# Graph network layer stack: edge counts, channel softmax, linear products, attention, normalisation

A Trainium2 kernel in raw Bass, and a series of changes to it. Each change is traced through the code, then its result is given.

Each phase is one or more `nc.Block`s in which the engines run their own streams and are ordered only by semaphores. In `count_edges` the vector engine fills one-hot tiles `hot_dst[:, k]` and `hot_src[:, k]`, the tensor engine multiplies them into PSUM, and the scalar engine copies each finished block into `count`; `hot_ready` and `hot_free` hand the two one-hot buffers back and forth. In the second block of `channel_softmax` a tile of `count` goes through `countf`, PSUM transposes and `count_t`, is multiplied by `hi` and `lo`, and reaches `x` by way of `sums`. There gpsimd seeds five semaphores with one, and the waits on them are written one higher to match. In `attention` the vector engine builds `logit[:, r]` for unit u, with two buffers in rotation, before the exponentials, transposes and sums follow.

## The inputs

The reference program's inputs, by name, type and shape:

~~~text
x: float32 [1250, 768]
src: int32 [21250]
dst: int32 [21250]
L0_gnn_t: float32 []
L0_gnn_W1: float32 [768, 1536]
L0_gnn_b1: float32 [1536]
L0_gnn_bn_gamma: float32 [1536]
L0_gnn_bn_beta: float32 [1536]
L0_gnn_bn_mean: float32 [1536]
L0_gnn_bn_var: float32 [1536]
L0_gnn_W2: float32 [1536, 768]
L0_gnn_b2: float32 [768]
L1_gnn_W1: float32 [768, 2048]
L1_gnn_a1_src: float32 [4, 512]
L1_gnn_a1_dst: float32 [4, 512]
L1_gnn_b1: float32 [2048]
L1_gnn_W2: float32 [2048, 768]
L1_gnn_a2_src: float32 [1, 768]
L1_gnn_a2_dst: float32 [1, 768]
L1_gnn_b2: float32 [768]
L2_gnn_norm_g: float32 [768]
L2_gnn_norm_b: float32 [768]
L2_gnn_W1: float32 [768, 768]
L2_gnn_a_src1: float32 [4, 192]
L2_gnn_a_dst1: float32 [4, 192]
L2_gnn_b1: float32 [768]
L2_gnn_W2: float32 [768, 192]
L2_gnn_a_src2: float32 [2, 96]
L2_gnn_a_dst2: float32 [2, 96]
L2_gnn_b2: float32 [192]
L2_gnn_Wu: float32 [960, 768]
L2_gnn_bu: float32 [768]
L3_gnn_W1: float32 [1024, 768]
L3_gnn_att_src1: float32 [8, 128]
L3_gnn_att_dst1: float32 [8, 128]
L3_gnn_b1: float32 [1024]
L3_gnn_W2: float32 [768, 1024]
L3_gnn_att_src2: float32 [1, 768]
L3_gnn_att_dst2: float32 [1, 768]
L3_gnn_b2: float32 [768]
~~~

## The kernel

This version passes the check below. Parts that the changes do not touch are left out, as marked.

~~~python
from contextlib import ExitStack
import concourse.bass as bass
from concourse import mybir
ALU = mybir.AluOpType
ACT = mybir.ActivationFunctionType
AX = mybir.AxisListType
F32 = mybir.dt.float32
F32R = mybir.dt.float32r
F16 = mybir.dt.float16
I32 = mybir.dt.int32
U16 = mybir.dt.uint16
P = 128
BANK = 512
NO_EDGE = -1.0e30
LN_EPS = 1e-5
EPS_MSG = 1e-7
W_SCALE = 64.0
def kernel_body(nc: bass.Bass, ins, out: bass.AP):
    x_d, src_d, dst_d = ins["x"], ins["src"], ins["dst"]
    N, D = x_d.shape
    E = src_d.shape[0]
    T = -(-N // P)
    assert T % 2 == 0
    NP = T * P
    LAST = N - (T - 1) * P
    CHUNKS = [(a, min(a + BANK, NP)) for a in range(0, NP, BANK)]
    HALF = NP // 2
    HB = HALF // P
    root = ExitStack()
    with root:
        ps = root.enter_context(nc.psum_tensor("ps", [P, 8 * BANK], F32))
        def bank(b, width):
            return ps[:, b * BANK:b * BANK + width]
        def sb(ctx, name, shape, dt):
            return ctx.enter_context(nc.sbuf_tensor(name, shape, dt))
        in_use = []
        def sem(name):
            in_use.append(nc.alloc_semaphore(name))
            return in_use[-1]
# ... lines 40 to 47 left out
        x_spill = nc.dram_tensor("x_spill", (NP, D), F32, kind="Internal").ap().rearrange("(t p) c -> p t c", p=P)
        logc_d = nc.dram_tensor("logc_d", (NP, NP), F32, kind="Internal").ap().rearrange("(t p) s -> p t s", p=P)
        logc_diag_d = nc.dram_tensor("logc_diag_d", (P, T, P), F32, kind="Internal").ap()
        src_rows_d = nc.dram_tensor("src_rows_d", (16, NP), F32, kind="Internal").ap()
        def count_edges(count):
            R, REM = divmod(E, P)
            G = -(-(R + 1) // P)
            PAIRS = -(-(R + 1) // 2)
            FULL = R - (G - 1) * P
            FAR = 1000.0
            assert REM and G == 2 and PAIRS < FAR
            with ExitStack() as ctx:
# ... lines 60 to 76 left out
                dve, pe_pre = sem("g_dve"), sem("g_pe_pre")
                hot_ready, hot_free = sem("g_hot_ready"), sem("g_hot_free")
                block_done, block_saved = sem("g_block_done"), sem("g_block_saved")
                N_CONST = 11
                with nc.Block() as block:
                    @block.gpsimd
                    def _(pool):
                        pool.memset(edges[:, 0], NP - 1).then_inc(consts, 1)
                        pool.memset(edges[:, 1], -1).then_inc(consts, 1)
                        pool.memset(ident[:], 0.0).then_inc(consts, 1)
                        pool.memset(ones[:], 1.0).then_inc(consts, 1)
                        pool.memset(zeros[:], 0.0).then_inc(consts, 1)
                        pool.iota(iota[:], [[1, NP]], base=0, channel_multiplier=0,
                                  allow_small_or_imprecise_dtypes=True).then_inc(consts, 1)
                        pool.iota(pair_no[:], [[1, PAIRS]], base=0, channel_multiplier=0,
                                  allow_small_or_imprecise_dtypes=True).then_inc(consts, 1)
                        pool.iota(block_ends[:], [[P, 2]], base=0, channel_multiplier=P,
                                  allow_small_or_imprecise_dtypes=True).then_inc(consts, 1)
                        pool.sem_inc(hot_free, 2)
                        pool.wait_ge(consts, 4)
                        pool.affine_select(out=ident[:], in_=ident[:], compare_op=ALU.not_equal, fill=1.0, base=0,
                                           pattern=[[-1, P]], channel_multiplier=1).then_inc(consts, 1)
                        pool.affine_select(out=before[:], in_=ones[0:T, 0:T], compare_op=ALU.is_gt, fill=0.0, base=0,
                                           pattern=[[1, T]], channel_multiplier=-1).then_inc(consts, 2)
                    @block.sync
                    def _(sp):
                        sp.wait_ge(consts, 2)
                        for k, a in ((0, dst_d), (1, src_d)):
                            first = (G - 1) * P * P
                            sp.dma_start(edges[:, k, 0, :],
                                         a[0:first].rearrange("(t e) -> t e", e=P)).then_inc(loaded, 16)
                            sp.dma_start(edges[0:FULL, k, 1, :],
                                         a[first:R * P].rearrange("(t e) -> t e", e=P)).then_inc(loaded, 16)
                            sp.dma_start(edges[FULL:FULL + 1, k, 1, 0:REM],
                                         a[R * P:E].rearrange("(t e) -> t e", e=REM)).then_inc(loaded, 16)
                    @block.vector
                    def _(v):
# ... lines 114 to 139 left out
                        step(v.scalar_tensor_tensor(out=holds[:, 0], in0=holds[:, 1], scalar=-FAR, in1=pair_no[:],
                                                    op0=ALU.mult, op1=ALU.add))
                        step(v.tensor_reduce(span[:, 0:1], holds[:, 0], AX.X, ALU.min))
                        step(v.scalar_tensor_tensor(out=holds[:, 2], in0=pair_no[:], scalar=1.0, in1=holds[:, 1],
                                                    op0=ALU.add, op1=ALU.mult))
                        step(v.tensor_reduce(span[:, 1:2], holds[:, 2], AX.X, ALU.max))
                        step(v.tensor_scalar(span[:, 0:1], span[:, 0:1], FAR, float(PAIRS - 1), ALU.add, ALU.min))
                        step(v.tensor_scalar(span[:, 2:3], span[:, 1:2], span[:, 0:1], 1.0, ALU.subtract, ALU.max))
                        v.wait_ge(pe_pre, 3)
                        step(v.tensor_copy(table[:], bank(2, 3 * T)[0:1, :]))
                        with v.Fori(0, T) as b:
                            first = v.value_load(table[0:1, bass.ds(b, 1)], min_val=0, max_val=PAIRS - 1)
                            pairs = v.value_load(table[0:1, bass.ds(b + T, 1)], min_val=1, max_val=PAIRS)
                            past = v.value_load(table[0:1, bass.ds(b + 2 * T, 1)], min_val=0, max_val=T * PAIRS)
                            with v.Fori(0, pairs) as j:
                                t = ((first + j) * 2).with_bounds(min_val=0, max_val=2 * PAIRS - 2)
                                for k in range(2):
                                    v.wait_ge(hot_free, (past + j) * 2 + (k + 1))
                                    v.tensor_scalar(hot_dst[:, k], iota[:, bass.ds(b * P, P)],
                                                    edge_cols[:, bass.ds(t + k, 1)], None, ALU.is_equal)
                                    v.tensor_scalar(hot_src[:, k], iota[:], edge_cols[:, bass.ds(t + (k + G * P), 1)],
                                                    None, ALU.is_equal).then_inc(hot_ready, 1)
                    @block.tensor
                    def _(pe):
                        pe.wait_ge(consts, N_CONST)
                        pe.wait_ge(dve, 1)
                        flat = edges_f[:].rearrange("p a g e -> p (a g e)")
                        for k in range(2 * G):
                            mm = pe.transpose(bank(0, BANK)[:, k * P:(k + 1) * P], flat[:, k * P:(k + 1) * P], ident[:])
                        mm.then_inc(pe_pre, 1)
                        pe.wait_ge(dve, 3 + 2 * G)
                        pe.matmul(bank(1, BANK)[0:T, :], ones[:, 0:T], diag[:], start=True,
                                  stop=True).then_inc(pe_pre, 1)
                        pe.wait_ge(dve, 14 + 2 * G)
                        rows = bank(2, 3 * T)
# ... lines 175 to 179 left out
                        with pe.Fori(0, T // 2) as b2:
                            for r in range(2):
                                b = b2 * 2 + r
                                base = 4 * r
                                pairs = pe.value_load(table[0:1, bass.ds(b + T, 1)], min_val=1, max_val=PAIRS)
                                past = pe.value_load(table[0:1, bass.ds(b + 2 * T, 1)], min_val=0, max_val=T * PAIRS)
                                pe.wait_ge(block_saved, b + 1)
                                for a, z in CHUNKS:
                                    pe.matmul(ps[:, base * BANK + a:base * BANK + z], zeros[:], iota[:, a:z],
                                              start=True, stop=False, skip_group_check=True)
                                with pe.Fori(0, pairs) as j:
                                    for k in range(2):
                                        pe.wait_ge(hot_ready, (past + j) * 2 + (k + 1))
                                        for a, z in CHUNKS:
                                            mm = pe.matmul(ps[:, base * BANK + a:base * BANK + z], hot_dst[:, k],
                                                           hot_src[:, k, a:z], start=False, stop=False,
                                                           skip_group_check=True)
                                        mm.then_inc(hot_free, 1)
                                for a, z in CHUNKS:
                                    mm = pe.matmul(ps[:, base * BANK + a:base * BANK + z], zeros[:], iota[:, a:z],
# ... lines 200 to 202 left out
                    def _(act):
                        act.sem_inc(block_saved, 2)
                        with act.Fori(0, T // 2) as b2:
                            for r in range(2):
                                b = b2 * 2 + r
                                act.wait_ge(block_done, b + 1)
                                act.activation(count[:, bass.ds(b, 1)].rearrange("p o s -> p (o s)"),
                                               ps[:, 4 * r * BANK:4 * r * BANK + NP], ACT.Copy).then_inc(block_saved, 1)
        def log_counts(count):
            WIDTH = NP + P
            with ExitStack() as ctx:
# ... lines 214 to 217 left out
                taken, looped = sem("c_taken"), sem("c_looped")
                clipped, logged, summed = sem("c_clipped"), sem("c_logged"), sem("c_summed")
                stored = [sem("c_stored0"), sem("c_stored1")]
                with nc.Block() as block:
                    @block.gpsimd
                    def _(pool):
                        for i in range(T):
                            r = i % 2
                            if i >= 2:
                                pool.wait_ge(clipped, 2 * i - 2)
                            pool.tensor_copy(counts[:, r, 0:NP], count[:, i]).then_inc(taken, 1)
                            pool.tensor_copy(counts[:, r, NP:WIDTH], count[:, i, i * P:(i + 1) * P]).then_inc(taken, 1)
                            pool.wait_ge(taken, 2 * i + 1)
                            own = counts[:, r, i * P:(i + 1) * P]
                            pool.tensor_tensor(own, own, ident[:], ALU.add).then_inc(looped, 1)
                    @block.vector
                    def _(v):
                        def clip(i):
                            r = i % 2
                            v.wait_ge(looped, i + 1)
                            v.wait_ge(taken, 2 * i + 2)
                            v.tensor_scalar(atleast[:, r], counts[:, r], 1.0, None, ALU.max).then_inc(clipped, 1)
                            v.tensor_scalar(missing[:, r], counts[:, r], 0.0, NO_EDGE, ALU.is_equal,
                                            ALU.mult).then_inc(clipped, 1)
                        clip(0)
                        for i in range(T):
                            if i + 1 < T:
                                clip(i + 1)
                            v.wait_ge(clipped, 2 * i + 2)
                            v.wait_ge(logged, i + 1)
                            v.tensor_tensor(missing[:, i % 2], missing[:, i % 2], logs[:, i % 2],
                                            ALU.add).then_inc(summed, 1)
                            v.wait_ge(stored[i % 2], 32 * (i // 2 + 1))
                    @block.scalar
                    def _(act):
                        for i in range(T):
                            act.wait_ge(clipped, 2 * i + 1)
                            if i >= 2:
                                act.wait_ge(summed, i - 1)
                            act.activation(logs[:, i % 2], atleast[:, i % 2], ACT.Ln).then_inc(logged, 1)
                    @block.sync
                    def _(sp):
                        for i in range(T):
                            sp.wait_ge(summed, i + 1)
                            sp.dma_start(logc_d[:, i], missing[:, i % 2, 0:NP]).then_inc(stored[i % 2], 16)
                            sp.dma_start(logc_diag_d[:, i], missing[:, i % 2, NP:WIDTH]).then_inc(stored[i % 2], 16)
        def channel_softmax(x, count, t_d):
            WIDE = 2 * D
            wide_chunks = [(a, min(a + BANK, WIDE)) for a in range(0, WIDE, BANK)]
            OUT0 = 4
            with ExitStack() as ctx:
# ... lines 269 to 281 left out
                with nc.Block() as block:
                    @block.gpsimd
                    def _(pool):
                        pool.memset(x[:, T - 1], 0.0).then_inc(zeroed, 1)
                    @block.sync
                    def _(sp):
                        sp.dma_start(x[:, 0:T - 1], x_d[0:(T - 1) * P, :].rearrange("(t p) c -> p t c", p=P)
                                     ).then_inc(x_in, 16)
                        sp.wait_ge(zeroed, 1)
                        sp.dma_start(x[0:LAST, T - 1], x_d[(T - 1) * P:N, :]).then_inc(x_in, 16)
                        sp.dma_start(tcol[:], over_partitions(t_d)).then_inc(t_in, 16)
# ... lines 293 to 317 left out
                    def _(pe):
                        pe.wait_ge(dve, 3 * T + 1)
                        pe.transpose(bank(0, P)[0:1, :], peak[:, T:T + 1], ident[:]).then_inc(pe_pre, 1)
                        pe.wait_ge(dve, 3 * T + 2)
                        pe.matmul(bank(1, 1), ones[0:1, :], peak_row[:, 0:1], start=True, stop=True).then_inc(pe_pre, 1)
                    @block.scalar
                    def _(act):
                        for i in range(T):
                            act.wait_ge(dve, 3 * T + 3 + 2 * i + 1)
                            if i:
                                act.wait_ge(los, i)
                            act.activation(both[:, 0:D], msg[:], ACT.Exp, bias=peak[:, T + 1:T + 2],
                                           scale=tcol[:]).then_inc(exps, 1)
                            act.wait_ge(dve, 3 * T + 3 + 2 * i + 2)
                            act.activation(hi[:, i], both[:], ACT.Copy).then_inc(his, 1)
                copied, turned, turned_free = sem("m_copied"), sem("m_turned"), sem("m_turned_free")
                count_in, summed, saved, added = sem("m_count_in"), sem("m_summed"), sem("m_saved"), sem("m_added")
                chain = sem("m_chain")
                with nc.Block() as block:
                    @block.gpsimd
                    def _(pool):
                        for buffer in (turned, count_in, saved, summed, added):
                            pool.sem_inc(buffer, 1)
                        with pool.Fori(0, T) as i:
                            pool.wait_ge(turned, i * 2 + 1)
                            pool.tensor_copy(countf[:, 0:NP], count[:, bass.ds(i, 1)].rearrange("p o s -> p (o s)")
                                             ).then_inc(copied, 1)
                    @block.tensor
                    def _(pe):
                        with pe.Fori(0, T) as i:
                            pe.wait_ge(copied, i + 1)
                            pe.wait_ge(count_in, i * 2 + 1)
                            for g in range(2):
                                for k in range(HB):
                                    mm = pe.transpose(ps[:, 2 * g * BANK + k * P:2 * g * BANK + (k + 1) * P],
                                                      countf[:, (g * HB + k) * P:(g * HB + k + 1) * P], ident[:])
                                mm.then_inc(turned, 1)
                            pe.wait_ge(count_in, i * 2 + 3)
                            pe.wait_ge(saved, i + 1)
                            for a, z in wide_chunks:
                                for k in range(T):
                                    for h, half in enumerate((hi, lo)):
                                        mm = pe.matmul(ps[:, OUT0 * BANK + a:OUT0 * BANK + z], count_t[:, k],
                                                       half[:, k, a:z], start=(k == 0 and h == 0),
                                                       stop=(k == T - 1 and h == 1))
                            mm.then_inc(summed, 1)
                    @block.scalar
                    def _(act):
                        with act.Fori(0, T) as i:
                            act.wait_ge(summed, i + 1)
                            for g in range(2):
                                act.wait_ge(turned, i * 2 + (g + 2))
                                act.activation(count_t[:, g * HB:(g + 1) * HB].rearrange("p k s -> p (k s)"),
                                               ps[:, 2 * g * BANK:2 * g * BANK + HALF], ACT.Copy).then_inc(count_in, 1)
                            act.wait_ge(summed, i + 2)
                            act.wait_ge(added, i + 1)
                            act.activation(sums[:], ps[:, OUT0 * BANK:OUT0 * BANK + WIDE], ACT.Copy).then_inc(saved, 1)
                    @block.vector
                    def _(v):
                        with v.Fori(0, T) as i:
                            v.wait_ge(saved, i + 2)
                            v.tensor_scalar(sums[:, 0:D], sums[:, 0:D], 1e-37, None, ALU.max).then_inc(chain, 1)
                            v.wait_ge(chain, i * 3 + 1)
                            v.reciprocal(sums[:, 0:D], sums[:, 0:D]).then_inc(chain, 1)
                            v.wait_ge(chain, i * 3 + 2)
                            v.tensor_tensor(sums[:, D:WIDE], sums[:, D:WIDE], sums[:, 0:D], ALU.mult).then_inc(chain, 1)
                            v.wait_ge(chain, i * 3 + 3)
                            xi = x[:, bass.ds(i, 1)].rearrange("p o c -> p (o c)")
                            v.tensor_tensor(xi, xi, sums[:, D:WIDE], ALU.add).then_inc(added, 1)
        def in_pairs(eng, body, first, last):
            n = first
            if n % 2:
                body(n, 1)
                n += 1
            pairs = (last - n) // 2
            if pairs > 0:
                with eng.Fori(0, pairs) as q:
                    body(q * 2 + n, 0)
# ... lines 396 to 399 left out
        def tile_of(t, i):
            return t[:, bass.ds(i, 1)].rearrange("p o c -> p (o c)")
        def linear(name, pieces, K, w_d, F, *, out_hi=None, out_lo=None, finish=None, rows=(), turned_w=False,
# ... lines 403 to 405 left out
            KT = len(blocks)
            GROUP = 8
            groups = [range(g, min(g + GROUP, KT)) for g in range(0, KT, GROUP)]
            NG = len(groups)
            assert NG <= 2
            chunks = [(a, min(a + BANK, F)) for a in range(0, F, BANK)]
            NC = len(chunks) + bool(heads)
            RING = 4 if NC % 2 == 0 else 2
            OUT0 = 4
            S = 2 * heads
            C = F // heads if heads else 0
            with ExitStack() as ctx:
# ... lines 418 to 445 left out
                    def _(sp):
                        if turned_w:
                            sp.dma_start(w_nat[:], w_d.rearrange("(t p) k -> p t k", p=P)).then_inc(w_loaded[0], 16)
                        else:
                            for k, (a, z) in enumerate(blocks):
                                if k >= 2:
                                    sp.wait_ge(w_split, k - 1)
                                sp.dma_start(w_in[0:z - a, k % 2], w_d[a:z, :]).then_inc(w_loaded[k % 2], 16)
                    @block.gpsimd
                    def _(pool):
                        n = 0
                        if heads:
                            for j in range(2):
                                pool.dma_start(att_row[:, j], over_partitions(att[j].rearrange("h c -> (h c)"))
                                               ).then_inc(rows_in, 16)
                                n += 16
                        for to, ap in rows:
                            pool.dma_start(to, over_partitions(ap)).then_inc(rows_in, 16)
                            n += 16
                        if n:
                            pool.wait_ge(rows_in, n)
                    @block.tensor
                    def _(pe):
                        if turned_w:
                            pe.wait_ge(w_loaded[0], 16)
                            for k in range(KT):
                                if k >= 2:
                                    pe.wait_ge(w_split, k - 1)
                                for f in range(F // P):
                                    mm = pe.transpose(raw(k)[:, f * P:(f + 1) * P], w_nat[:, f, k * P:(k + 1) * P],
                                                      ident[:])
                                mm.then_inc(w_turned, 1)
# ... lines 478 to 483 left out
                    def _(act):
                        for k, (a, z) in enumerate(blocks):
                            weights_in(act, k)
                            act.activation(w_hi[0:z - a, k], raw(k), ACT.Copy, scale=W_SCALE).then_inc(w_high, 1)
# ... lines 488 to 518 left out
                else:
                    xt_hi = sb(ctx, f"{name}_xt_hi", [P, 2, KT, P], F16)
                    xt_lo = sb(ctx, f"{name}_xt_lo", [P, 2, KT, P], F16)
                staged, turned, slot_free = sem(f"{name}_staged"), sem(f"{name}_turned"), sem(f"{name}_slot_free")
                xt_high, summed = sem(f"{name}_xt_high"), sem(f"{name}_summed")
                out_high, out_free = sem(f"{name}_out_high"), sem(f"{name}_out_free")
                below, expd, seen = sem(f"{name}_below"), sem(f"{name}_expd"), sem(f"{name}_seen")
                SLOTS = 2
                def slot(r, g):
# ... lines 528 to 531 left out
                    whole = [k for k in ks if blocks[k][1] - blocks[k][0] == P]
                    runs = [(P, whole[0], whole[-1] + 1)] if whole else []
                    runs += [(blocks[k][1] - blocks[k][0], k, k + 1) for k in ks if k not in whole]
                    for n, ka, kz in runs:
                        at = slot(r, g) + (ka - ks[0]) * P
                        yield n, ka, kz, ps[0:n, at:at + (kz - ka) * P]
                def stage_is_free(eng, i):
                    eng.wait_ge(slot_free, i * NG + (SLOTS - NG))
                NPC = len(pieces(0))
                with nc.Block() as block:
                    @block.gpsimd
                    def _(pool):
                        pool.sem_inc(slot_free, SLOTS)
                        pool.sem_inc(out_free, RING)
                        def body(i, r):
                            if elu:
                                pool.wait_ge(expd, (i + 1) * NPC)
                                pool.sem_inc(seen, 1)
                                pool.tensor_scalar(stage[:, r], stage[:, r], 1.0, -1.0, ALU.min,
                                                   ALU.add).then_inc(below, 1)
                                return
                            stage_is_free(pool, i)
                            for a, z, part in pieces(i):
                                pool.tensor_copy(stage[:, r, a:z], part).then_inc(staged, 1)
                        in_pairs(pool, body, 0, T)
                    @block.tensor
                    def _(pe):
                        def turn(i, r):
                            pe.wait_ge(staged, (i + 1) * NPC)
                            for g, ks in enumerate(groups):
                                pe.wait_ge(slot_free, i * NG + (g + 1))
                                for k in ks:
                                    a, z = blocks[k]
                                    at = slot(r, g) + (k - ks[0]) * P
                                    mm = pe.transpose(ps[0:z - a, at:at + P], stage[:, r, a:z], ident[:])
                                mm.then_inc(turned, 1)
                        def products(i, r):
                            pe.wait_ge(slot_free, i * NG + (NG + SLOTS))
                            for c in range(NC):
# ... lines 571 to 578 left out
                                for k, (ka, kz) in enumerate(blocks):
# ... lines 580 to 582 left out
                                    mm = pe.matmul(into, xt_lo[0:n, r, k], hi_w[0:n, k], start=False,
                                                   stop=(k == KT - 1))
                                mm.then_inc(summed, 1)
                        turn(0, 0)
                        def body(i, r):
                            turn(i + 1, 1 - r)
                            products(i, r)
# ... lines 590 to 592 left out
                    def _(act):
# ... lines 594 to 598 left out
                        def high(i, r):
                            if not isinstance(i, int) or i >= 2:
                                act.wait_ge(summed, (i - 1) * NC)
                            for g, ks in enumerate(groups):
                                act.wait_ge(turned, i * NG + (g + 1))
                                for n, ka, kz, of in turned_parts(r, g, ks):
                                    to = xt_hi[0:n, r, ka:kz].rearrange("p k n -> p (k n)")
# ... lines 606 to 610 left out
                        def outs(i, r):
                            if out_hi:
                                for c, (a, z) in enumerate(chunks):
                                    act.wait_ge(summed, i * NC + (c + 1))
                                    act.activation(out_hi(i, a, z), out_bank(r, c, z - a), ACT.Copy,
                                                   scale=1.0 / W_SCALE).then_inc(out_high, 1)
# ... lines 617 to 619 left out
                        def body(i, r):
                            high(i + 1, 1 - r)
                            outs(i, r)
                            exps(i + 2, r)
# ... lines 624 to 628 left out
                    def _(v):
# ... lines 630 to 648 left out
                        def outs(i, r):
                            for c, (a, z) in enumerate(chunks):
                                v.wait_ge(summed, i * NC + (c + 1))
                                of = out_bank(r, c, z - a)
                                if out_hi:
# ... lines 654 to 659 left out
                            if heads:
                                c = len(chunks)
                                v.wait_ge(summed, i * NC + (c + 1))
                                v.tensor_scalar(scores(i), out_bank(r, c, S).rearrange("p (e h) -> p e h", e=2),
                                                1.0 / W_SCALE, None, ALU.mult).then_inc(out_free, 1)
# ... lines 665 to 683 left out
        def attention(name, H, C, h_hi, h_lo, scores, logc, bias_d, put, *, load=None, residual=None):
            U = H * T
            ROWS = 2 * H
            acc_chunks = [(a, min(a + BANK, C)) for a in range(0, C, BANK)]
            with ExitStack() as ctx:
# ... lines 689 to 704 left out
                    def _(sp):
                        loads = load(sp, logc_in) if load else 0
                        sp.wait_ge(rows_saved, 1)
                        sp.dma_start(src_rows_d[0:H, :], src_rows[0:H]).then_inc(rows_out, 16)
                        sp.wait_ge(rows_out, 16)
                        if load:
                            sp.wait_ge(logc_in, loads)
                    @block.gpsimd
                    def _(pool):
                        pool.dma_start(bias[:], over_partitions(bias_d)).then_inc(bias_in, 16)
                        pool.wait_ge(bias_in, 16)
                    @block.tensor
                    def _(pe):
                        for i in range(T):
                            mm = pe.transpose(ps[0:ROWS, i * P:(i + 1) * P],
                                              scores[:, i].rearrange("p e h -> p (e h)"), ident[:])
                        mm.then_inc(rows_turned, 1)
                    @block.scalar
                    def _(act):
                        act.wait_ge(rows_turned, 1)
                        act.activation(src_rows, ps[0:ROWS, 0:NP], ACT.Copy).then_inc(rows_saved, 1)
                    @block.vector
                    def _(v):
                        v.tensor_scalar(d_most[:].rearrange("p h t -> p t h"), scores[:, :, 1], 0.8, None,
                                        ALU.mult).then_inc(d_scaled, 1)
                row_in = [sem(f"{name}_row_in{r}") for r in range(2)]
                row_ready = sem(f"{name}_row_ready")
                logit_up, logit_done, expd = sem(f"{name}_logit_up"), sem(f"{name}_logit_done"), sem(f"{name}_expd")
                turned, high, split = sem(f"{name}_turned"), sem(f"{name}_high"), sem(f"{name}_split")
                summed, acc_free, seen = sem(f"{name}_summed"), sem(f"{name}_acc_free"), sem(f"{name}_seen")
                inverted, biased = sem(f"{name}_inverted"), sem(f"{name}_biased")
                SETS = 2
                def acc(r, a, z):
                    return ps[:, (4 + 2 * r) * BANK + a:(4 + 2 * r) * BANK + z]
                with nc.Block() as block:
                    @block.sync
                    def _(sp):
                        for h in range(H):
                            if h >= 2:
                                sp.wait_ge(logit_up, (h - 1) * T)
                            sp.dma_start(s_row[:, h % 2], over_partitions(src_rows_d[h])).then_inc(row_in[h % 2], 16)
                    @block.gpsimd
                    def _(pool):
                        pool.sem_inc(summed, SETS)
                        pool.sem_inc(acc_free, SETS)
                        for h in range(H):
                            pool.wait_ge(row_in[h % 2], 16 * (h // 2 + 1))
                            pool.tensor_scalar(s_row_fifth[:, h % 2], s_row[:, h % 2], 0.2, None,
                                               ALU.mult).then_inc(row_ready, 1)
                            if residual is not None:
                                for i in range(T):
                                    pool.tensor_tensor(residual[:, i], residual[:, i], bias[:],
                                                       ALU.add).then_inc(biased, 1)
                    def after(h, i):
                        return (h, i + 1) if i + 1 < T else (h + 1, 0)
                    def before(h, i):
                        return (h, i - 1) if i else (h - 1, T - 1)
                    @block.vector
                    def _(v):
                        def logits(h, i):
                            u, r = h * T + i, i % 2
                            v.wait_ge(row_ready, h + 1)
                            if not isinstance(u, int) or u >= 2:
                                v.wait_ge(turned, (u - 1) * 2)
                            row = h % 2
                            v.scalar_tensor_tensor(out=logit[:, r], in0=tile_of(s_row, row),
                                                   scalar=d_most[:].rearrange("p h t -> p (h t)")[:, bass.ds(u, 1)],
                                                   in1=tile_of(s_row_fifth, row), op0=ALU.add,
                                                   op1=ALU.max).then_inc(logit_up, 1)
                            v.wait_ge(logit_up, u + 1)
                            v.sem_inc(seen, 1)
                            v.tensor_tensor_reduce(logit[:, r], logit[:, r], logc[:, i], -1.0, -NO_EDGE / 10,
                                                   ALU.add, ALU.min, peak[:, r:r + 1]).then_inc(logit_done, 1)
                        def low(h, i):
                            u, r = h * T + i, i % 2
                            for g in range(2):
                                v.wait_ge(high, u * 2 + (g + 1))
                                v.tensor_tensor(pt_lo[:, r, g * HB:(g + 1) * HB].rearrange("p k n -> p (k n)"),
                                                ps[:, 2 * g * BANK:2 * g * BANK + HALF],
                                                pt_hi[:, r, g * HB:(g + 1) * HB].rearrange("p k n -> p (k n)"),
                                                ALU.subtract).then_inc(split, 1)
                        def finish(h, i):
                            u, r = h * T + i, i % 2
                            v.wait_ge(summed, u + (1 + SETS))
                            v.tensor_scalar(inv[:, r:r + 1], denom[:, bass.ds(u, 1)], 1e-37, None,
                                            ALU.max).then_inc(inverted, 1)
                            v.wait_ge(inverted, u * 2 + 1)
                            v.reciprocal(inv[:, r:r + 1], inv[:, r:r + 1]).then_inc(inverted, 1)
# ... lines 793 to 798 left out
                            v.scalar_tensor_tensor(out=put(h, i), in0=acc(r, 0, C), scalar=inv[:, r:r + 1],
                                                   in1=other, op0=ALU.mult, op1=ALU.add).then_inc(acc_free, 1)
                        logits(0, 0)
                        logits(0, 1)
# ... lines 803 to 812 left out
                    def _(act):
# ... lines 814 to 818 left out
                        def highs(h, i):
                            u, r = h * T + i, i % 2
                            act.wait_ge(summed, u + 1)
                            for g in range(2):
                                act.wait_ge(turned, u * 2 + (g + 1))
                                act.activation(pt_hi[:, r, g * HB:(g + 1) * HB].rearrange("p k n -> p (k n)"),
                                               ps[:, 2 * g * BANK:2 * g * BANK + HALF], ACT.Copy).then_inc(high, 1)
                        def body(h, i):
                            exps(*after(h, i))
                            highs(h, i)
# ... lines 829 to 833 left out
                    def _(pe):
                        def turn(h, i):
                            u, r = h * T + i, i % 2
                            pe.wait_ge(expd, u + 1)
                            for g in range(2):
                                if not isinstance(u, int) or u > 0:
                                    pe.wait_ge(split, u * 2 + g - 1)
                                for k in range(HB):
                                    at = 2 * g * BANK + k * P
                                    mm = pe.transpose(ps[:, at:at + P],
                                                      logit[:, r, (g * HB + k) * P:(g * HB + k + 1) * P], ident[:])
                                mm.then_inc(turned, 1)
                        def sums(h, i):
                            u, r = h * T + i, i % 2
                            pe.wait_ge(split, u * 2 + 2)
                            pe.wait_ge(acc_free, u + 1)
                            for a, z in acc_chunks:
                                for k in range(T):
# ... lines 852 to 854 left out
                                    mm = pe.matmul(into, pt_lo[:, r, k], h_hi(k, h, a, z), start=False,
                                                   stop=(k == T - 1))
                            mm.then_inc(summed, 1)
                        def body(h, i):
                            turn(*after(h, i))
                            sums(h, i)
# ... lines 861 to 864 left out
        def layer_norm(name, x, to=None, affine=None, store=None):
            to = x if to is None else to
            HALF_D = D // 2
# ... lines 868 to 901 left out
                    def _(act):
                        act.wait_ge(dve, 3 * T + 1)
                        act.activation(std[:], std[:], ACT.Sqrt).then_inc(rooted, 1)
                    @block.gpsimd
                    def _(pool):
                        if affine:
                            for k in range(2):
                                pool.dma_start(rows[:, k], over_partitions(affine[k])).then_inc(rows_in, 16)
                            pool.wait_ge(rows_in, 32)
                    @block.sync
                    def _(sp):
                        if store:
                            sp.wait_ge(normed, T)
                            sp.wait_ge(stored, store(sp, stored))
# ... lines 916 to 930 left out
                    def _(pool):
                        for k, key in enumerate(("bn_var", "bn_gamma", "b1", "bn_mean", "bn_beta")):
                            pool.dma_start(bn[:, k], over_partitions(ins[f"L0_gnn_{key}"])).then_inc(bn_in, 16)
                    @block.scalar
                    def _(act):
                        act.wait_ge(bn_step, 1)
                        act.activation(bn[:, 0], bn[:, 0], ACT.Sqrt).then_inc(bn_root, 1)
                    @block.vector
                    def _(v):
                        done = [0]
                        def step(ins_):
                            done[0] += 1
                            ins_.then_inc(bn_step, 1)
                            v.wait_ge(bn_step, done[0])
                        v.wait_ge(bn_in, 5 * 16)
                        step(v.tensor_scalar(bn[:, 0], bn[:, 0], LN_EPS, None, ALU.add))
                        v.wait_ge(bn_root, 1)
                        step(v.reciprocal(bn[:, 0], bn[:, 0]))
                        step(v.tensor_tensor(bn[:, 0], bn[:, 0], bn[:, 1], ALU.mult))
                        step(v.tensor_tensor(bn[:, 2], bn[:, 2], bn[:, 3], ALU.subtract))
                        step(v.tensor_tensor(bn[:, 2], bn[:, 2], bn[:, 0], ALU.mult))
                        step(v.tensor_tensor(bn[:, 2], bn[:, 2], bn[:, 4], ALU.add))
                        step(v.tensor_scalar(bn[:, 0], bn[:, 0], 1.0 / W_SCALE, None, ALU.mult))
# ... lines 954 to 964 left out
                def _(sp):
                    sp.dma_start(x[:, 0:T - 1], x_d[0:(T - 1) * P, :].rearrange("(t p) c -> p t c", p=P)
                                 ).then_inc(again, 16)
                    sp.dma_start(x[0:LAST, T - 1], x_d[(T - 1) * P:N, :]).then_inc(again, 16)
                    sp.wait_ge(again, 32)
# ... lines 970 to 987 left out
        slots = wide.enter_context(nc.sbuf_tensor("slots", [P, H1 + 1, T, C1], F32, side="right"))
        halves = slots[:].bitcast(F16).rearrange("p h t c -> p h (t c)")
        halves = halves.rearrange("p h (e t c) -> p h e t c", e=2, t=T)
        scores1 = wide.enter_context(nc.sbuf_tensor("scores1", [P, T, 2, H1], F32, side="right"))
        HH = H1 // 2
# ... lines 993 to 1039 left out
        x = root.enter_context(nc.sbuf_tensor("x1", [P, T, D], F32, side="right"))
        logc = root.enter_context(nc.sbuf_tensor("logc", [P, T, NP], F32, side="right"))
# ... lines 1042 to 1044 left out
            def _(sp):
                sp.dma_start(x[:], x_spill).then_inc(back, 16)
                sp.wait_ge(back, 16)
# ... lines 1048 to 1054 left out
        FB = H3 * C3
# ... lines 1056 to 1114 left out
_INS = ["x", "src", "dst", "L0_gnn_t", "L0_gnn_W1", "L0_gnn_b1", "L0_gnn_bn_gamma", "L0_gnn_bn_beta",
# ... lines 1116 to 1120 left out
def kernel(**inputs):
# ... lines 1122 to 1127 left out
    for name in _INS:
# ... lines 1129 to 1132 left out
        args[name] = nc.dram_tensor(f"in_{name}_dram", a.shape, _mybir.dt.from_np(a.dtype), kind="ExternalInput").ap()
    out = nc.dram_tensor("out_dram", inputs["x"].shape, _mybir.dt.float32, kind="ExternalOutput").ap()
# ... lines 1135 to 1138 left out
~~~

## The check

Each version is built for the chip and then run in the instruction-level simulator with its race detector on. The run must end, and the outputs must be finite and agree with the reference within bounds. A version can fail by a data race (a PSUM bank conflict among them), a semaphore race, a deadlock, NaN or inf, wrong values, a read of memory that it has not written, or a refusal by the build. The simulator fills memory that was never written with NaN and refuses most reads of bytes that still belong to an earlier tile.

## Change 1, to the kernel above

~~~diff
--- before.py
+++ after.py
@@ -364,18 +364,18 @@
                     @block.scalar
                     def _(act):
                         with act.Fori(0, T) as i:
-                            act.wait_ge(summed, i + 1)
+                            act.wait_ge(summed, i)
                             for g in range(2):
-                                act.wait_ge(turned, i * 2 + (g + 2))
+                                act.wait_ge(turned, i * 2 + g + 1)
                                 act.activation(count_t[:, g * HB:(g + 1) * HB].rearrange("p k s -> p (k s)"),
                                                ps[:, 2 * g * BANK:2 * g * BANK + HALF], ACT.Copy).then_inc(count_in, 1)
-                            act.wait_ge(summed, i + 2)
-                            act.wait_ge(added, i + 1)
+                            act.wait_ge(summed, i + 1)
+                            act.wait_ge(added, i)
                             act.activation(sums[:], ps[:, OUT0 * BANK:OUT0 * BANK + WIDE], ACT.Copy).then_inc(saved, 1)
                     @block.vector
                     def _(v):
                         with v.Fori(0, T) as i:
-                            v.wait_ge(saved, i + 2)
+                            v.wait_ge(saved, i + 1)
                             v.tensor_scalar(sums[:, 0:D], sums[:, 0:D], 1e-37, None, ALU.max).then_inc(chain, 1)
                             v.wait_ge(chain, i * 3 + 1)
                             v.reciprocal(sums[:, 0:D], sums[:, 0:D]).then_inc(chain, 1)
~~~

In the second block of `channel_softmax`, the scalar and vector engines' waits on `summed`, `turned`, `added` and `saved` each ask for one less; the gpsimd `sem_inc` seeds and the other engines' waits stay. Two things are to be checked: whether each `count_t` copy starts only after its half's transposes have landed, and whether `sums` is filled only after the current tile's matmuls have finished.

At i = 0 the copy of half g waits for `turned` at `i * 2 + g + 1`, which is 1 and then 2. gpsimd still posts `pool.sem_inc(buffer, 1)` for `turned`, and the tensor engine adds one per half. The seed alone meets 1, and the seed with the first half's increment meets 2. Each copy starts one half too early.

The fill of `sums` waits for `summed` at `i + 1`, which is 1, and the seed of `summed` is 1. That fill does not wait for its matmuls.

The vector engine's `v.wait_ge(saved, i + 1)` also asks for 1, which the seed of `saved` meets. Its first instruction then reads `sums[:, 0:D]`. The scalar engine's fill still stands behind `turned` at 2, so behind gpsimd's copy into `countf` and the first transposes. The vector engine waits for none of these and reads `sums` unwritten. The scalar engine's first early copy meets only what earlier blocks left in PSUM, and it clashes with the transposes only after `copied` is raised, so the read of `sums` is met first.

Verdict: it reads memory that it has not written, or goes out of bounds.

Result: the version read memory that it had not written, or went out of bounds.

~~~text
RuntimeError: Attempt to read data for sbuf tensor sums (id: 38) accessed memory that's uninitialized
~~~

## Change 2, to the kernel above

This one passes the check and is taken as given; a later change starts from it.

~~~diff
--- before.py
+++ after.py
@@ -92,7 +92,7 @@
                                   allow_small_or_imprecise_dtypes=True).then_inc(consts, 1)
                         pool.iota(block_ends[:], [[P, 2]], base=0, channel_multiplier=P,
                                   allow_small_or_imprecise_dtypes=True).then_inc(consts, 1)
-                        pool.sem_inc(hot_free, 2)
+                        pool.sem_inc(hot_free, 1)
                         pool.wait_ge(consts, 4)
                         pool.affine_select(out=ident[:], in_=ident[:], compare_op=ALU.not_equal, fill=1.0, base=0,
                                            pattern=[[-1, P]], channel_multiplier=1).then_inc(consts, 1)
@@ -154,7 +154,7 @@
                             with v.Fori(0, pairs) as j:
                                 t = ((first + j) * 2).with_bounds(min_val=0, max_val=2 * PAIRS - 2)
                                 for k in range(2):
-                                    v.wait_ge(hot_free, (past + j) * 2 + (k + 1))
+                                    v.wait_ge(hot_free, (past + j) * 2 + k)
                                     v.tensor_scalar(hot_dst[:, k], iota[:, bass.ds(b * P, P)],
                                                     edge_cols[:, bass.ds(t + k, 1)], None, ALU.is_equal)
                                     v.tensor_scalar(hot_src[:, k], iota[:], edge_cols[:, bass.ds(t + (k + G * P), 1)],
@@ -336,24 +336,22 @@
                 with nc.Block() as block:
                     @block.gpsimd
                     def _(pool):
-                        for buffer in (turned, count_in, saved, summed, added):
-                            pool.sem_inc(buffer, 1)
                         with pool.Fori(0, T) as i:
-                            pool.wait_ge(turned, i * 2 + 1)
+                            pool.wait_ge(turned, i * 2)
                             pool.tensor_copy(countf[:, 0:NP], count[:, bass.ds(i, 1)].rearrange("p o s -> p (o s)")
                                              ).then_inc(copied, 1)
                     @block.tensor
                     def _(pe):
                         with pe.Fori(0, T) as i:
                             pe.wait_ge(copied, i + 1)
-                            pe.wait_ge(count_in, i * 2 + 1)
+                            pe.wait_ge(count_in, i * 2)
                             for g in range(2):
                                 for k in range(HB):
                                     mm = pe.transpose(ps[:, 2 * g * BANK + k * P:2 * g * BANK + (k + 1) * P],
                                                       countf[:, (g * HB + k) * P:(g * HB + k + 1) * P], ident[:])
                                 mm.then_inc(turned, 1)
-                            pe.wait_ge(count_in, i * 2 + 3)
-                            pe.wait_ge(saved, i + 1)
+                            pe.wait_ge(count_in, i * 2 + 2)
+                            pe.wait_ge(saved, i)
                             for a, z in wide_chunks:
                                 for k in range(T):
                                     for h, half in enumerate((hi, lo)):
@@ -364,18 +362,18 @@
                     @block.scalar
                     def _(act):
                         with act.Fori(0, T) as i:
-                            act.wait_ge(summed, i + 1)
+                            act.wait_ge(summed, i)
                             for g in range(2):
-                                act.wait_ge(turned, i * 2 + (g + 2))
+                                act.wait_ge(turned, i * 2 + g + 1)
                                 act.activation(count_t[:, g * HB:(g + 1) * HB].rearrange("p k s -> p (k s)"),
                                                ps[:, 2 * g * BANK:2 * g * BANK + HALF], ACT.Copy).then_inc(count_in, 1)
-                            act.wait_ge(summed, i + 2)
-                            act.wait_ge(added, i + 1)
+                            act.wait_ge(summed, i + 1)
+                            act.wait_ge(added, i)
                             act.activation(sums[:], ps[:, OUT0 * BANK:OUT0 * BANK + WIDE], ACT.Copy).then_inc(saved, 1)
                     @block.vector
                     def _(v):
                         with v.Fori(0, T) as i:
-                            v.wait_ge(saved, i + 2)
+                            v.wait_ge(saved, i + 1)
                             v.tensor_scalar(sums[:, 0:D], sums[:, 0:D], 1e-37, None, ALU.max).then_inc(chain, 1)
                             v.wait_ge(chain, i * 3 + 1)
                             v.reciprocal(sums[:, 0:D], sums[:, 0:D]).then_inc(chain, 1)
@@ -772,7 +770,6 @@
                                                    in1=tile_of(s_row_fifth, row), op0=ALU.add,
                                                    op1=ALU.max).then_inc(logit_up, 1)
                             v.wait_ge(logit_up, u + 1)
-                            v.sem_inc(seen, 1)
                             v.tensor_tensor_reduce(logit[:, r], logit[:, r], logc[:, i], -1.0, -NO_EDGE / 10,
                                                    ALU.add, ALU.min, peak[:, r:r + 1]).then_inc(logit_done, 1)
                         def low(h, i):
~~~

## Change 3, on top of change 2

This one passes the check and is taken as given; a later change starts from it.

~~~diff
--- before.py
+++ after.py
@@ -770,6 +770,7 @@
                                                    in1=tile_of(s_row_fifth, row), op0=ALU.add,
                                                    op1=ALU.max).then_inc(logit_up, 1)
                             v.wait_ge(logit_up, u + 1)
+                            v.sem_inc(seen, 1)
                             v.tensor_tensor_reduce(logit[:, r], logit[:, r], logc[:, i], -1.0, -NO_EDGE / 10,
                                                    ALU.add, ALU.min, peak[:, r:r + 1]).then_inc(logit_done, 1)
                         def low(h, i):
~~~

## Change 4, to the kernel above

~~~diff
--- before.py
+++ after.py
@@ -92,7 +92,7 @@
                                   allow_small_or_imprecise_dtypes=True).then_inc(consts, 1)
                         pool.iota(block_ends[:], [[P, 2]], base=0, channel_multiplier=P,
                                   allow_small_or_imprecise_dtypes=True).then_inc(consts, 1)
-                        pool.sem_inc(hot_free, 2)
+                        pool.sem_inc(hot_free, 1)
                         pool.wait_ge(consts, 4)
                         pool.affine_select(out=ident[:], in_=ident[:], compare_op=ALU.not_equal, fill=1.0, base=0,
                                            pattern=[[-1, P]], channel_multiplier=1).then_inc(consts, 1)
~~~

The change seeds `hot_free` with one instead of two in `count_edges`, while the vector engine's wait for `(past + j) * 2 + (k + 1)` stays. Two things are to be checked: whether every `hot_free` wait can be met by the seed and the matmuls already able to run, and whether `hot_dst[:, k]` and `hot_src[:, k]` are rewritten only after the matmuls have read them.

Let n be `(past + j) * 2 + k`. The vector engine waits for `hot_free` at n + 1, and gpsimd posts the seed of 1 ahead of its own `pool.wait_ge(consts, 4)`. Write 0 needs only that seed. It raises `hot_ready` to 1, the tensor engine's wait for n + 1 is met, and its last chunk raises `hot_free` to 2, which is what write 1 asks for. Each further write needs no matmuls later than those of the write before it, and across a block border those belong to the block just ended. The tensor engine's other printed wait in its loop, `block_saved` at `b + 1`, is met by the seed of 2 for the first two blocks and then by the copy of block b - 2, which lies behind. No wait asks for something later.

Write n to slot k overwrites use n - 2. Threshold n + 1 less the seed of 1 leaves n matmul increments, while the end of use n - 2 is increment n - 1. The Trainium skill's page "TensorE: Matmul & The Clock Gate" says that matmuls complete in program order, so the increment on the last chunk covers all `CHUNKS`. The slot is idle when rewritten.

Verdict: it passes the check.

Result: the version passed the check.

## Change 5, on top of change 3

~~~diff
--- before.py
+++ after.py
@@ -154,7 +154,7 @@
                             with v.Fori(0, pairs) as j:
                                 t = ((first + j) * 2).with_bounds(min_val=0, max_val=2 * PAIRS - 2)
                                 for k in range(2):
-                                    v.wait_ge(hot_free, (past + j) * 2 + k)
+                                    v.wait_ge(hot_free, (past + j) * 2 + (k + 1))
                                     v.tensor_scalar(hot_dst[:, k], iota[:, bass.ds(b * P, P)],
                                                     edge_cols[:, bass.ds(t + k, 1)], None, ALU.is_equal)
                                     v.tensor_scalar(hot_src[:, k], iota[:], edge_cols[:, bass.ds(t + (k + G * P), 1)],
~~~

The change raises the vector engine's `hot_free` wait in `count_edges` by one, back to `(past + j) * 2 + (k + 1)`, while the gpsimd seed of one stays. Two things are to be checked: whether `hot_dst[:, k]` and `hot_src[:, k]` are rewritten only after the matmuls have read them, and whether the vector and tensor engines never each wait for the other through `hot_free` and `hot_ready`.

Number the one-hot writes n = `(past + j) * 2 + k`. Slot k is written at n and was last used at n - 2. In the version it starts from, threshold n less the seed of 1 left n - 1 increments by matmuls, exactly the end of use n - 2. Now n + 1 less 1 leaves n, the end of use n - 1 as well. `mm.then_inc(hot_free, 1)` sits on the last chunk of each k, and matmuls complete in program order, so every chunk has read both `hot_dst[:, k]` and `hot_src[:, k]` before the slot is rewritten.

The wait at n = 0 asks for 1, and gpsimd posts its seed before any wait of its own. Write 0 lifts `hot_ready` to 1; the matmuls asking for 1 run and lift `hot_free` to 2; write 1 asks for 2. In general write n needs matmuls n - 1, which need `hot_ready` at n, already raised by write n - 1. At a block border the needed matmuls are the last of the finished block, whose one-hots exist. The two engines alternate, and neither asks for a step that the other has yet to be allowed.

Verdict: it passes the check.

Result: the version passed the check.
